# A change to a kernel

A Trainium2 kernel in Tile. Each change is traced through the code before it is run; then its result is given, and at the end why.

## The inputs

From the reference program:

~~~python
kernel_name = 'mk_adj_preln_d2_adj_256_8bd7a6'
def setup_inputs(seed: int = 0):
    np.random.seed(seed)
    _w = jnp.asarray
    def _rec_inputs():
        import jax
        import jax.numpy as jnp
        _gk = jax.random.key(seed)
        x = -0.0002928 + 1 * jax.random.normal(jax.random.fold_in(_gk, 1), (16, 1024, 256), jnp.float32)
        _a = jax.random.bernoulli(jax.random.fold_in(_gk, 2), 0.00390625, (1024, 1024))
        _a = jnp.logical_or(_a, jnp.swapaxes(_a, -1, -2))
        _a = jnp.logical_or(_a, jnp.eye(1024, dtype=bool))
        _af = _a.astype(jnp.float32)
        _af = _af * jax.random.uniform(jax.random.fold_in(_gk, 3), (1024, 1024), jnp.float32, 0.05, 5.06092)
        adj = _af
        return x, adj
    x, adj = _rec_inputs()
    def _L0_gnn_setup():
        import jax, jax.numpy as jnp
        import numpy as np
        HEADS = 4
        key = jax.random.key(seed)
        k1, k2, k3 = jax.random.split(key, 3)
        B, N, C = (16, 1024, 256)
        x = jax.random.normal(k1, (B, N, C), dtype=jnp.float32)
        para = jnp.ones((1, C, 32, 32), dtype=jnp.float32)
        adj = jax.random.normal(k2, (N, N), dtype=jnp.float32)
        kv_w = jax.random.normal(k3, (C, 2 * C), dtype=jnp.float32) * 0.02
        return {'x': x, 'para': para, 'adj': adj, 'kv_w': kv_w}
    _L0_gnn_all = _L0_gnn_setup()
    _L0_gnn_in = {k: v for k, v in _L0_gnn_all.items() if k in ('para', 'kv_w', )}
    del _L0_gnn_all
    def _L1_gnn_setup():
        import jax, jax.numpy as jnp
        import numpy as np
        EPS = 1e-05
        def _batchnorm(x, gamma, beta):
            mu = jnp.mean(x, axis=0)
            var = jnp.var(x, axis=0)
            return (x - mu) * jax.lax.rsqrt(var + EPS) * gamma + beta
        key = jax.random.key(seed)
        ks = jax.random.split(key, 4)
        b, n, d, h, o = (32, 2048, 256, 512, 256)
        features = jax.random.normal(ks[0], (b, n, d), dtype=jnp.float32)
        A = jax.random.uniform(ks[1], (n, n), dtype=jnp.float32)
        lim1 = float(np.sqrt(6.0 / (d + h)))
        W1 = jax.random.uniform(ks[2], (h, d), minval=-lim1, maxval=lim1, dtype=jnp.float32)
        b1 = jnp.zeros((h,), jnp.float32)
        lim2 = float(np.sqrt(6.0 / (h + o)))
        W2 = jax.random.uniform(ks[3], (o, h), minval=-lim2, maxval=lim2, dtype=jnp.float32)
        b2 = jnp.zeros((o,), jnp.float32)
        g1 = jnp.ones((h,), jnp.float32)
        be1 = jnp.zeros((h,), jnp.float32)
        g2 = jnp.ones((o,), jnp.float32)
        be2 = jnp.zeros((o,), jnp.float32)
        return {'features': features, 'A': A, 'W1': W1, 'b1': b1, 'g1': g1, 'be1': be1, 'W2': W2, 'b2': b2, 'g2': g2, 'be2': be2}
    _L1_gnn_all = _L1_gnn_setup()
    _L1_gnn_in = {k: v for k, v in _L1_gnn_all.items() if k in ('W1', 'b1', 'g1', 'be1', 'W2', 'b2', 'g2', 'be2', )}
    del _L1_gnn_all
    return {
        "x": x,
        "adj": adj,
        "L0_gnn_para": _L0_gnn_in["para"],
        "L0_gnn_kv_w": _L0_gnn_in["kv_w"],
        "L1_gnn_W1": _L1_gnn_in["W1"],
        "L1_gnn_b1": _L1_gnn_in["b1"],
        "L1_gnn_g1": _L1_gnn_in["g1"],
        "L1_gnn_be1": _L1_gnn_in["be1"],
        "L1_gnn_W2": _L1_gnn_in["W2"],
        "L1_gnn_b2": _L1_gnn_in["b2"],
        "L1_gnn_g2": _L1_gnn_in["g2"],
        "L1_gnn_be2": _L1_gnn_in["be2"],
    }
~~~

## The kernel

This version passes the check below. Lines that stand in the diff are not repeated here, as marked.

~~~python
import math
from contextlib import ExitStack
import concourse.bass as bass
import concourse.tile as tile
from concourse import mybir
from concourse._compat import with_exitstack
from concourse.masks import make_identity
F32 = mybir.dt.float32
AF = mybir.ActivationFunctionType
ALU = mybir.AluOpType
AX = mybir.AxisListType
PSUM = bass.MemoryType.PSUM
DRAM = bass.MemoryType.DRAM
P = 128
HEADS = 4
EPS = 1e-5
@with_exitstack
def gnn_two_layers_kernel(
    ctx: ExitStack,
    tc: tile.TileContext,
    x: bass.AP,
    adj: bass.AP,
    adj_t: bass.AP,
    para: bass.AP,
    kv_w: bass.AP,
    w1_t: bass.AP,
    w2_t: bass.AP,
    vecs: bass.AP,
    out: bass.AP,
):
    nc = tc.nc
    B, N, C = x.shape
    H1 = w1_t.shape[1]
    NT = N // P
    CC = C // P
    HC = H1 // P
# ... lines 37 to 45 stand in the diff
    dram = ctx.enter_context(tc.tile_pool(name="dram", bufs=1, space=DRAM))
    ident = const.tile([P, P], F32, name="ident")
    make_identity(nc, ident)
    neg_half = const.tile([P, NT], F32, name="neg_half")
    nc.gpsimd.memset(neg_half, -0.5)
    vec = const.tile([P, 18], F32, name="vec")
    nc.sync.dma_start(out=vec, in_=vecs)
    b1, g1, be1 = (vec[:, i * HC : (i + 1) * HC] for i in range(3))
    b2, g2, be2 = (vec[:, 3 * HC + i * CC : 3 * HC + (i + 1) * CC] for i in range(3))
# ... lines 55 to 64 stand in the diff
        nc.gpsimd.tensor_tensor(dst, tmp, neg_half[:, : dst.shape[1]], op=ALU.pow)
    def layers(shifted):
        kind = "s" if shifted else "f"
        st = ExitStack()
        big = st.enter_context(tc.tile_pool(name=f"big_{kind}", bufs=1))
        p1 = st.enter_context(tc.tile_pool(name=f"p1_{kind}", bufs=1))
        p2 = st.enter_context(tc.tile_pool(name=f"p2_{kind}", bufs=2))
        p3 = st.enter_context(tc.tile_pool(name=f"p3_{kind}", bufs=3))
        p4 = st.enter_context(tc.tile_pool(name=f"p4_{kind}", bufs=4))
# ... lines 74 to 91 stand in the diff
            return t
        load_x(0)
        kvw = big.tile([P, CC, 2 * C], F32, name="kvw")
        nc.sync.dma_start(out=kvw, in_=kv_w.rearrange("(k p) j -> p k j", p=P))
# ... lines 96 to 106 stand in the diff
                pt = bank(f"cbp_{name}_{g}")
                for j in range(4):
# ... lines 109 to 198 stand in the diff
                        t = g * (FB // P) + j
# ... lines 200 to 279 stand in the diff
            if b == B - 1:
                parts.sort(key=lambda part: part[1])
            for g, j in parts:
# ... lines 283 to 322 stand in the diff
                    pass
        def shifted_attention(b):
            for hd in range(HEADS):
                k, e = divmod(hd, 2)
                r = slice(e * HD, (e + 1) * HD)
                for t in range(NT):
                    name = f"{b}_{hd}_{t}"
                    sc = ps_sc.tile([P, N], F32, tag="sc", name=f"sc_{name}")
                    for g in range(NH):
                        nc.tensor.matmul(
                            sc[:, g * FB : (g + 1) * FB],
                            qs[b][k][r, t * P : (t + 1) * P],
                            ks[b][k][r, g * FB : (g + 1) * FB],
                            start=True,
                            stop=True,
                        )
                    sm = p2.tile([P, 3], F32, tag="smx", name=f"smx_{name}")
                    nc.vector.tensor_reduce(sm[:, 0:1], sc, AX.X, ALU.max, negate=True)
                    pr = p5.tile([P, N], F32, tag="p", name=f"p_{name}")
                    nc.scalar.activation(
                        pr, sc, AF.Exp, bias=sm[:, 0:1], accum_out=sm[:, 1:2]
                    )
                    nc.vector.reciprocal(sm[:, 2:3], sm[:, 1:2])
                    pt = p5.tile([P, N], F32, tag="p", name=f"pt_{name}")
                    for g in range(NH):
                        tp = bank(f"tp_{name}_{g}")
                        for j in range(FB // P):
                            m = g * (FB // P) + j
                            nc.tensor.transpose(
                                tp[:, j * P : (j + 1) * P], pr[:, m * P : (m + 1) * P], ident
                            )
                        nc.scalar.copy(pt[:, g * FB : (g + 1) * FB], tp)
                    po = bank(f"po_{name}")
                    for m in range(NT):
                        nc.tensor.matmul(
                            po[:, :HD],
                            pt[:, m * P : (m + 1) * P],
                            vs[b][k][:, m, r],
                            start=(m == 0),
                            stop=(m == NT - 1),
                        )
                    dst = xs[b][:, t, hd * HD : (hd + 1) * HD]
                    nc.vector.scalar_tensor_tensor(
                        dst, po[:, :HD], sm[:, 2:3], dst, op0=ALU.mult, op1=ALU.add
                    )
        def scores(b, k, f, g):
            made = []
            for m in (2 * g, 2 * g + 1):
                sc = ps_sc.tile([P, 2, FB], F32, tag="sc", name=f"sc_{b}_{k}_{f}_{m}")
                for e in range(2):
                    r = slice(e * HD, (e + 1) * HD)
                    nc.tensor.matmul(
                        sc[:, e, :],
                        ks[b][k][r, m * P : (m + 1) * P],
                        qs[b][k][r, f * FB : (f + 1) * FB],
                        start=True,
                        stop=True,
                    )
                pr = p5.tile([P, 2, FB], F32, tag="p", name=f"p_{b}_{k}_{f}_{m}")
                nc.scalar.activation(pr, sc, AF.Exp)
                made.append(pr)
            return made
        class Unit:
            def __init__(self, b, k, f):
                self.at = (b, k, f)
                self.name = f"{b}_{k}_{f}"
# ... lines 389 to 395 stand in the diff
                    self.held = None
                else:
                    nc.vector.tensor_add(self.acc, self.acc, pr)
            def values(self, g, prs):
                b, k, f = self.at
                if g == 0:
                    self.o = ps_o.tile([P, FB], F32, tag="o", name=f"o_{self.name}")
                for i, pr in enumerate(prs):
                    m = 2 * g + i
                    for e in range(2):
                        r = slice(e * HD, (e + 1) * HD)
                        nc.tensor.matmul(
                            self.o[r, :],
                            vs[b][k][:, m, r],
                            pr[:, e, :],
                            start=(m == 0),
# ... lines 412 to 472 stand in the diff
                        unit.add(adds.pop(0))
                    if cost is None:
                        break
# ... lines 476 to 499 stand in the diff
        yp = st.enter_context(tc.tile_pool(name=f"yp_{kind}", bufs=1))
        xp = st.enter_context(tc.tile_pool(name=f"xp_{kind}", bufs=5))
        io = st.enter_context(tc.tile_pool(name=f"io_{kind}", bufs=3))
        ps = st.enter_context(tc.tile_pool(name=f"ps_{kind}", bufs=4, space=PSUM))
        def affine(stats, gamma, beta, n, name):
            mv = wp.tile([P, n, 2], F32, name=f"mv_{name}")
            sm = wp.tile([P, 4, n], F32, name=f"sm_{name}")
            for j in range(n):
                nc.vector.bn_aggr(mv[:, j, :], stats[:, j].rearrange("p a s -> p (a s)"))
            s, sh, rstd, tmp = (sm[:, i, :] for i in range(4))
            rsqrt(rstd, mv[:, :, 1], EPS, tmp)
            nc.vector.tensor_mul(s, rstd, gamma)
            nc.vector.tensor_mul(sh, mv[:, :, 0], s)
            nc.vector.tensor_sub(sh, beta, sh)
            return s, sh
        xos = []
        def load_x1():
            b = len(xos)
            pool, tag = (xp, "xo") if b % 8 < 5 else (io, "yin")
            xo = pool.tile([P, NT, C], F32, tag=tag, name=f"xo_{kind}_{b}")
            nc.sync.dma_start(out=xo, in_=x1_d[b])
            xos.append(xo)
        with st:
            w2 = wp.tile([P, HC, C], F32, name="w2")
            nc.sync.dma_start(out=w2, in_=w2_t.rearrange("(k p) c -> p k c", p=P))
            s1, sh1 = affine(stats1, g1, be1, HC, "1")
            y2 = [yp.tile([P, CC, N], F32, name=f"y2_{kind}_{b}") for b in range(B)]
            for i in range(B * NH):
                b, g = divmod(i, NH)
                y = io.tile([P, HC, FB], F32, tag="yin", name=f"yin_{kind}_{i}")
                nc.sync.dma_start(out=y, in_=y1_d[i])
                for j in range(HC):
                    nc.scalar.activation(
                        y[:, j, :],
                        y[:, j, :],
                        AF.Relu,
                        bias=sh1[:, j : j + 1],
                        scale=s1[:, j : j + 1],
                    )
                for k in range(CC):
                    pz = ps.tile([P, FB], F32, tag="pz", name=f"pz_{kind}_{i}_{k}")
                    for j in range(HC):
                        nc.tensor.matmul(
                            pz,
                            w2[:, j, k * P : (k + 1) * P],
                            y[:, j, :],
                            start=(j == 0),
                            stop=(j == HC - 1),
                        )
                    dst = y2[b][:, k, g * FB : (g + 1) * FB]
                    nc.vector.tensor_scalar_add(dst, pz, b2[:, k : k + 1])
                    nc.vector.bn_stats(stats2[:, k, i, :], dst)
                if i % 4 == 3 and len(xos) < 5:
                    load_x1()
                if i == B * NH // 2 and midway is not None:
                    midway(ps.tile([P, FB], F32, tag="pz", name=f"good_{kind}")[:, 0:1])
            s2, sh2 = affine(stats2, g2, be2, CC, "2")
            for b in range(B):
                while len(xos) < min(b + 8, B):
                    load_x1()
                xo = xos[b]
                for k in range(CC):
                    nc.scalar.activation(
                        y2[b][:, k, :],
                        y2[b][:, k, :],
                        AF.Identity,
                        bias=sh2[:, k : k + 1],
                        scale=s2[:, k : k + 1],
                    )
                for g in range(NT // 2):
                    pt = ps.tile([P, 2, C], F32, tag="pz", name=f"pt_{kind}_{b}_{g}")
                    for j in range(2):
                        t = 2 * g + j
                        for k in range(CC):
                            nc.tensor.transpose(
                                pt[:, j, k * P : (k + 1) * P],
                                y2[b][:, k, t * P : (t + 1) * P],
                                ident,
                            )
                    dst = xo[:, 2 * g : 2 * g + 2, :]
                    nc.vector.tensor_add(dst, pt, dst)
                nc.gpsimd.dma_start(out=out[b].rearrange("(t p) c -> p t c", p=P), in_=xo)
    fp = ctx.enter_context(tc.tile_pool(name="fp", bufs=1))
# ... lines 583 to 594 stand in the diff
    again = nc.values_load(bad[0:1, 0:1], min_val=0, max_val=P)
    with tc.If(again > 0):
        layers(True)
        second("s")
def kernel(**inputs):
    import numpy as _np
    import concourse.bacc as _bacc
    from concourse.bass_utils import run_bass_kernel_spmd as _run
    a = {k: _np.asarray(v) for k, v in inputs.items()}
    B, N, C = a["x"].shape
    def columns(v):
        return v.reshape(-1, P).T
    arrays = {
        "x": a["x"],
        "adj": a["adj"],
        "adj_t": a["adj"].T,
        "para": a["L0_gnn_para"].reshape(C, N),
        "kv_w": a["L0_gnn_kv_w"],
        "w1_t": a["L1_gnn_W1"].T,
        "w2_t": a["L1_gnn_W2"].T,
        "vecs": _np.concatenate(
            [columns(a["L1_gnn_" + n]) for n in ("b1", "g1", "be1", "b2", "g2", "be2")], axis=1
        ),
    }
    arrays = {f"in_{k}_dram": _np.ascontiguousarray(v) for k, v in arrays.items()}
    nc = _bacc.Bacc("TRN2", target_bir_lowering=False, num_devices=1)
    args = [
        nc.dram_tensor(k, v.shape, mybir.dt.from_np(v.dtype), kind="ExternalInput").ap()
        for k, v in arrays.items()
    ]
    args.append(nc.dram_tensor("out_0_dram", (B, N, C), F32, kind="ExternalOutput").ap())
    with tile.TileContext(nc) as tc:
        gnn_two_layers_kernel(tc, *args)
    r = _run(nc, [arrays], core_ids=[0])
    return r.results[0]["out_0_dram"]
~~~

## The check

Each version is built for the chip and then run in the instruction-level simulator with its race detector on. The run must end, and the outputs must be finite and agree with the reference within bounds. A version can fail by a data race, a semaphore race, a deadlock, NaN or inf, wrong values, a read of memory that it has not written, or a refusal by the build. The simulator fills memory that was never written with NaN and refuses most reads of bytes that still belong to an earlier tile. Tile gives a tile its slot at its first write; tiles of one tag take their slots in the order in which the code first writes them, while other ready work may be reordered; a deadlock over slots is found when the kernel is built.

## Change 1, to the kernel above

~~~diff
--- before.py
+++ after.py
@@ -37,9 +37,9 @@
     HD = C // HEADS
     FB = 512
     NH = N // FB
-    QW = 256
-    NQ = N // QW
-    TH = NT // 2
+    TH = 2
+    NP = NT // TH
+    HW = P // 2
     NG = NT // 2
     SCALE = (1.0 + 1e-06) / (math.sqrt(HD) + 1e-06)
     const = ctx.enter_context(tc.tile_pool(name="const", bufs=1))
@@ -55,10 +55,11 @@
     stats1 = const.tile([P, HC, B * NH, 6], F32, name="stats1")
     stats2 = const.tile([P, CC, B * NH, 6], F32, name="stats2")
     x1_d = [dram.tile([P, NT, C], F32, name=f"x1_d{b}") for b in range(B)]
+    aht_d = dram.tile([NH, NP, P, TH, FB], F32, name="aht_d")
     y1_d = [dram.tile([P, HC, FB], F32, name=f"y1_d{i}") for i in range(B * NH)]
     UNITS = B * CC * NH
-    seen = const.tile([P, 2, UNITS], F32, name="seen")
-    ones = const.tile([P, HD], F32, name="ones")
+    seen = const.tile([P, UNITS, FB // P, 2], F32, name="seen")
+    ones = const.tile([P, 1], F32, name="ones")
     nc.gpsimd.memset(ones, 1.0)
     def rsqrt(dst, src, add, tmp):
         nc.gpsimd.tensor_scalar_add(tmp, src, add)
@@ -74,18 +75,29 @@
         p5 = st.enter_context(tc.tile_pool(name=f"p5_{kind}", bufs=5))
         ps_sc = st.enter_context(tc.tile_pool(name=f"ps_sc_{kind}", bufs=2, space=PSUM))
         ps_o = st.enter_context(tc.tile_pool(name=f"ps_o_{kind}", bufs=1, space=PSUM))
-        ps_mm = st.enter_context(tc.tile_pool(name=f"ps_mm_{kind}", bufs=3, space=PSUM))
+        ps_t = st.enter_context(tc.tile_pool(name=f"ps_t_{kind}", bufs=1, space=PSUM))
+        ps_mm = st.enter_context(tc.tile_pool(name=f"ps_mm_{kind}", bufs=2, space=PSUM))
         xs, hs, hts, ats, qs, ks, vs = {}, {}, {}, {}, {}, {}, {}
+        csums, cbcs, weighted = {}, {}, {}
+        complete = set()
         def bank(name):
             return ps_mm.tile([P, FB], F32, tag="mm", name=name)
+        def product(dst, left, right, start, stop):
+            for e in range(2):
+                r = slice(e * HW, (e + 1) * HW)
+                nc.tensor.matmul(dst[r], left[:, r], right, start=start, stop=stop)
         def load_x(b):
             xs[b] = p3.tile([P, NT, C], F32, tag="x", name=f"x_{b}")
-            nc.sync.dma_start(out=xs[b], in_=x[b].rearrange("(t p) c -> p t c", p=P))
+            for half in range(2):
+                t = slice(half * NT // 2, (half + 1) * NT // 2)
+                nc.sync.dma_start(
+                    out=xs[b][:, t], in_=x[b].rearrange("(t p) c -> p t c", p=P)[:, t]
+                )
         def load_adj(q, th, name):
-            t = p3.tile([P, TH, QW], F32, tag="adj", name=name)
+            t = p4.tile([P, TH, FB], F32, tag="adj", name=name)
             nc.sync.dma_start(
                 out=t,
-                in_=adj[th * TH * P : (th + 1) * TH * P, q * QW : (q + 1) * QW].rearrange(
+                in_=adj[th * TH * P : (th + 1) * TH * P, q * FB : (q + 1) * FB].rearrange(
                     "(t p) m -> p t m", p=P
                 ),
             )
@@ -96,11 +108,10 @@
         para_sb = big.tile([P, CC, N], F32, name="para_sb")
         nc.sync.dma_start(out=para_sb, in_=para.rearrange("(k p) n -> p k n", p=P))
         w1 = big.tile([P, CC, H1], F32, name="w1")
-        aht = big.tile([P, NT, N], F32, name="aht")
-        rows = big.tile([P, NQ, NT], F32, name="rows")
+        rows = big.tile([P, NH, NT], F32, name="rows")
         def broadcast_row(dst, col, name):
             for g in range(NT // 4):
-                cb = p1.tile([P, 4, P], F32, tag="cb", name=f"cb_{name}_{g}")
+                cb = p2.tile([P, 4, P], F32, tag="cb", name=f"cb_{name}_{g}")
                 nc.vector.tensor_copy(
                     cb, col[:, 4 * g : 4 * g + 4].unsqueeze(2).to_broadcast([P, 4, P])
                 )
@@ -109,90 +120,78 @@
                     nc.tensor.transpose(pt[:, j * P : (j + 1) * P], cb[:, j, :], ident)
                 nc.scalar.copy(dst[:, g * FB : (g + 1) * FB], pt)
                 yield 0.5
-        def graph():
+        def load_adj_t(t, name):
+            tile_ = p4.tile([P, N], F32, tag="adj", name=f"{name}_{t}")
+            nc.sync.dma_start(out=tile_, in_=adj_t[t * P : (t + 1) * P, :])
+            return tile_
+        deg_sm = big.tile([P, 6, NT], F32, name="deg")
+        row, diag, col, deg, tmp_deg, dinv = (deg_sm[:, i, :] for i in range(6))
+        def degrees():
             nc.sync.dma_start(out=w1, in_=w1_t.rearrange("(k p) j -> p k j", p=P))
+            nc.vector.tensor_reduce(row, rows.rearrange("p q t -> p t q"), AX.X, ALU.add)
             for t in range(NT):
-                nc.sync.dma_start(
-                    out=aht[:, t, :], in_=adj_t.rearrange("(t p) n -> p t n", p=P)[:, t, :]
-                )
-            sm = big.tile([P, 6, NT], F32, name="deg")
-            row, diag, col, deg, tmp, dinv = (sm[:, i, :] for i in range(6))
-            nc.vector.tensor_reduce(row, rows.rearrange("p q t -> p t q"), AX.X, ALU.add)
-            yield 0.5
-            for t in range(NT):
-                blk = aht[:, t, t * P : (t + 1) * P]
-                nc.vector.tensor_add(blk, blk, ident)
-                db = p1.tile([P, P], F32, tag="cb", name=f"db_{t}")
-                nc.vector.tensor_mul(db, blk, ident)
+                a = load_adj_t(t, "at1")
+                db = p2.tile([P, P], F32, tag="cb", name=f"db_{t}")
+                nc.vector.tensor_mul(db, a[:, t * P : (t + 1) * P], ident)
                 nc.vector.tensor_reduce(diag[:, t : t + 1], db, AX.X, ALU.add)
-                nc.vector.tensor_reduce(col[:, t : t + 1], aht[:, t, :], AX.X, ALU.add)
-                yield 1.0
+                nc.vector.tensor_reduce(col[:, t : t + 1], a, AX.X, ALU.add)
+                yield 0.0
             nc.vector.tensor_add(deg, col, row)
             nc.vector.tensor_sub(deg, deg, diag)
-            rsqrt(dinv, deg, 1.0, tmp)
-            yield 2.0
+            rsqrt(dinv, deg, 1.0, tmp_deg)
+            yield 0.0
+        def graph():
             dbc = p1.tile([P, N], F32, tag="cbc", name="dbc")
             yield from broadcast_row(dbc, dinv, "deg")
             for t in range(NT):
+                a = load_adj_t(t, "at2")
+                blk = a[:, t * P : (t + 1) * P]
+                nc.vector.tensor_add(blk, blk, ident)
                 nc.vector.scalar_tensor_tensor(
-                    aht[:, t, :], aht[:, t, :], dinv[:, t : t + 1], dbc, op0=ALU.mult, op1=ALU.mult
+                    a, a, dinv[:, t : t + 1], dbc, op0=ALU.mult, op1=ALU.mult
                 )
-                yield 1.0
-        csums = {}
+                for g in range(NH):
+                    nc.gpsimd.dma_start(
+                        out=aht_d[g, t // TH, :, t % TH, :], in_=a[:, g * FB : (g + 1) * FB]
+                    )
+                yield 0.0
         def norm_relu(b, first):
             tag = "a" if first else "b"
             src = xs[b]
             st6 = p2.tile([P, NT, 6], F32, tag="st6", name=f"st6_{tag}_{b}")
             mv = p2.tile([P, NT, 2], F32, tag="mv", name=f"mv_{tag}_{b}")
             sm = p2.tile([P, 3, NT], F32, tag="lnsm", name=f"lnsm_{tag}_{b}")
-            rstd, shift, tmp = (sm[:, i, :] for i in range(3))
-            for t in range(NT):
-                nc.vector.bn_stats(st6[:, t, :], src[:, t, :])
-                nc.vector.bn_aggr(mv[:, t, :], st6[:, t, :])
-            rsqrt(rstd, mv[:, :, 1], EPS, tmp)
-            nc.vector.scalar_tensor_tensor(
-                shift, mv[:, :, 0], -1.0, rstd, op0=ALU.mult, op1=ALU.mult
-            )
             if first:
                 csums[b] = p2.tile([P, NT], F32, tag="csum", name=f"csum_{b}")
-            h = p1.tile([P, NT, C], F32, tag="h", name=f"h_{tag}_{b}")
+            h = p2.tile([P, NT, C], F32, tag="h", name=f"h_{tag}_{b}")
             hs[tag, b] = h
-            for t in range(NT):
-                nc.scalar.activation(
-                    h[:, t, :],
-                    src[:, t, :],
-                    AF.Relu,
-                    bias=shift[:, t : t + 1],
-                    scale=rstd[:, t : t + 1],
-                    accum_out=csums[b][:, t : t + 1] if first else None,
+            for half in range(2):
+                ts = range(half * NT // 2, (half + 1) * NT // 2)
+                sl = slice(ts[0], ts[-1] + 1)
+                rstd, shift, tmp = (sm[:, i, sl] for i in range(3))
+                for t in ts:
+                    nc.vector.bn_stats(st6[:, t, :], src[:, t, :])
+                    nc.vector.bn_aggr(mv[:, t, :], st6[:, t, :])
+                rsqrt(rstd, mv[:, sl, 1], EPS, tmp)
+                nc.vector.scalar_tensor_tensor(
+                    shift, mv[:, sl, 0], -1.0, rstd, op0=ALU.mult, op1=ALU.mult
                 )
-            yield 0.0
-        def queries(b):
-            h, csum = hs["a", b], csums[b]
-            cbc = p1.tile([P, N], F32, tag="cbc", name=f"cbc_{b}")
-            yield from broadcast_row(cbc, csum, f"c{b}")
-            def weights(q, th):
-                a = load_adj(q, th, f"adj_{b}_{q}_{th}")
-                w = p3.tile([P, TH, QW], F32, tag="w", name=f"w_{b}_{q}_{th}")
-                if b == 0:
-                    nc.vector.tensor_reduce(
-                        rows[:, q, th * TH : (th + 1) * TH], a, AX.X, ALU.add
-                    )
-                for t in range(TH):
+                for t in ts:
                     nc.scalar.activation(
-                        w[:, t, :],
-                        cbc[:, q * QW : (q + 1) * QW],
-                        AF.Abs,
-                        bias=csum[:, th * TH + t : th * TH + t + 1],
-                        scale=-1.0,
-                    )
-                nc.scalar.activation(w, w, AF.Tanh, scale=-0.5 / C)
-                nc.vector.scalar_tensor_tensor(w, w, 1.0, a, op0=ALU.add, op1=ALU.mult)
-                return w
-            ws = [weights(0, 0), weights(0, 1)]
-            ht = p1.tile([P, CC, N], F32, tag="ht", name=f"ht_{b}")
-            hts[b] = ht
+                        h[:, t, :],
+                        src[:, t, :],
+                        AF.Relu,
+                        bias=sm[:, 1, t : t + 1],
+                        scale=sm[:, 0, t : t + 1],
+                        accum_out=csums[b][:, t : t + 1] if first else None,
+                    )
+                yield 0.0
+        def transposed(b):
+            h = hs["a", b]
+            hts[b] = []
             for k in range(CC):
+                ht = p3.tile([P, N], F32, tag="ht", name=f"ht_{b}_{k}")
+                hts[b].append(ht)
                 for g in range(NH):
                     pt = bank(f"htp_{b}_{k}_{g}")
                     for j in range(FB // P):
@@ -200,80 +199,120 @@
                         nc.tensor.transpose(
                             pt[:, j * P : (j + 1) * P], h[:, t, k * P : (k + 1) * P], ident
                         )
-                    nc.scalar.copy(ht[:, k, g * FB : (g + 1) * FB], pt)
+                    copy = nc.scalar.copy if g else nc.vector.tensor_copy
+                    copy(ht[:, g * FB : (g + 1) * FB], pt)
                     yield 0.5
+        def weights(b, upto):
+            csum, cbc = csums[b], cbcs[b]
+            made = weighted.setdefault(b, [])
+            while len(made) <= min(upto, NH * NP - 1):
+                q, th = divmod(len(made), NP)
+                a = load_adj(q, th, f"adj_{b}_{q}_{th}")
+                w = p3.tile([P, TH, FB], F32, tag="w", name=f"w_{b}_{q}_{th}")
+                if b == 0:
+                    nc.vector.tensor_reduce(
+                        rows[:, q, th * TH : (th + 1) * TH], a, AX.X, ALU.add
+                    )
+                for t in range(TH):
+                    nc.scalar.activation(
+                        w[:, t, :],
+                        cbc[:, q * FB : (q + 1) * FB],
+                        AF.Abs,
+                        bias=csum[:, th * TH + t : th * TH + t + 1],
+                        scale=-1.0,
+                    )
+                nc.scalar.activation(w, w, AF.Tanh, scale=-0.5 / C)
+                nc.vector.scalar_tensor_tensor(w, w, 1.0, a, op0=ALU.add, op1=ALU.mult)
+                made.append(w)
+        def differences(b):
+            cbcs[b] = p1.tile([P, N], F32, tag="cbc", name=f"cbc_{b}")
+            yield from broadcast_row(cbcs[b], csums[b], f"c{b}")
+            weights(b, 2)
+        def queries(b):
+            h = hs["a", b]
             qs[b] = [p4.tile([P, N], F32, tag="q", name=f"q_{b}_{k}") for k in range(CC)]
-            for q in range(NQ):
-                now, ws = ws, []
-                for k in range(CC):
-                    pg = bank(f"pg_{b}_{q}_{k}")
-                    for t in range(NT):
-                        nc.tensor.matmul(
-                            pg[:, :QW],
-                            h[:, t, k * P : (k + 1) * P],
-                            now[t // TH][:, t % TH, :],
-                            start=(t == 0),
-                            stop=(t == NT - 1),
-                        )
-                    dst = qs[b][k][:, q * QW : (q + 1) * QW]
-                    nc.vector.tensor_mul(dst, pg[:, :QW], para_sb[:, k, q * QW : (q + 1) * QW])
-                    nc.scalar.activation(dst, dst, AF.Relu, scale=SCALE)
-                    if q + 1 < NQ:
-                        ws.append(weights(q + 1, k))
-                    yield 3.5
+            for q in range(NH):
+                cols = slice(q * FB, (q + 1) * FB)
+                pgs = [bank(f"pg_{b}_{q}_{k}") for k in range(CC)]
+                for th in range(NP):
+                    i = q * NP + th
+                    weights(b, i + 2)
+                    for k in range(CC):
+                        for j in range(TH):
+                            t = th * TH + j
+                            product(
+                                pgs[k],
+                                h[:, t, k * P : (k + 1) * P],
+                                weighted[b][i][:, j, :],
+                                t == 0,
+                                t == NT - 1,
+                            )
+                        if th == NP - 1:
+                            dst = qs[b][k][:, cols]
+                            nc.vector.tensor_mul(dst, pgs[k], para_sb[:, k, cols])
+                            nc.scalar.activation(dst, dst, AF.Relu, scale=SCALE)
+                        yield 1.71
         def keys_values(b):
             ht = hts[b]
-            ks[b] = [p3.tile([P, N], F32, tag="k", name=f"k_{b}_{k}") for k in range(CC)]
+            ks[b] = [p4.tile([P, N], F32, tag="k", name=f"k_{b}_{k}") for k in range(CC)]
             for j in range(CC):
                 for g in range(NH):
+                    cols = slice(g * FB, (g + 1) * FB)
                     pk = bank(f"pk_{b}_{j}_{g}")
                     for k in range(CC):
-                        nc.tensor.matmul(
-                            pk,
-                            kvw[:, k, j * P : (j + 1) * P],
-                            ht[:, k, g * FB : (g + 1) * FB],
-                            start=(k == 0),
-                            stop=(k == CC - 1),
-                        )
-                    nc.scalar.copy(ks[b][j][:, g * FB : (g + 1) * FB], pk)
-                    yield 1.75
-            vs[b] = [p3.tile([P, NT, P], F32, tag="v", name=f"v_{b}_{k}") for k in range(CC)]
+                        product(
+                            pk, kvw[:, k, j * P : (j + 1) * P], ht[k][:, cols], k == 0, k == CC - 1
+                        )
+                    nc.scalar.copy(ks[b][j][:, cols], pk)
+                    yield 1.71
+            vs[b] = [p4.tile([P, NT, P], F32, tag="v", name=f"v_{b}_{k}") for k in range(CC)]
             for g in range(NT // 2):
                 pv = bank(f"pv_{b}_{g}").rearrange("p (j c) -> p j c", j=2)
                 for j in range(2):
                     t = 2 * g + j
                     for k in range(CC):
-                        nc.tensor.matmul(
+                        product(
                             pv[:, j, :],
-                            ht[:, k, t * P : (t + 1) * P],
+                            ht[k][:, t * P : (t + 1) * P],
                             kvw[:, k, C : 2 * C],
-                            start=(k == 0),
-                            stop=(k == CC - 1),
+                            k == 0,
+                            k == CC - 1,
                         )
                 for k in range(CC):
                     nc.vector.tensor_copy(
                         vs[b][k][:, 2 * g : 2 * g + 2, :], pv[:, :, k * P : (k + 1) * P]
                     )
-                yield 1.75
+                yield 1.71
         def aggregate(b):
             h = hs["b", b]
-            at = p1.tile([P, NH, CC, FB], F32, tag="ht", name=f"at_{b}")
-            ats[b] = at
+            pieces = []
+            def load(upto):
+                while len(pieces) <= min(upto, NH * NP - 1):
+                    g, th = divmod(len(pieces), NP)
+                    a = p4.tile([P, TH, FB], F32, tag="adj", name=f"aht_{b}_{g}_{th}")
+                    nc.sync.dma_start(out=a, in_=aht_d[g, th])
+                    pieces.append(a)
+            ats[b] = []
             for g in range(NH):
-                for k in range(CC):
-                    pa = bank(f"pa_{b}_{g}_{k}")
-                    for t in range(NT):
-                        nc.tensor.matmul(
-                            pa,
-                            h[:, t, k * P : (k + 1) * P],
-                            aht[:, t, g * FB : (g + 1) * FB],
-                            start=(t == 0),
-                            stop=(t == NT - 1),
-                        )
-                        if t % 4 == 3 and t + 1 < NT:
-                            yield 3.45
-                    nc.vector.tensor_copy(at[:, g, k, :], pa)
-                    yield 3.45
+                at = p3.tile([P, CC, FB], F32, tag="ht", name=f"at_{b}_{g}")
+                ats[b].append(at)
+                pas = [bank(f"pa_{b}_{g}_{k}") for k in range(CC)]
+                for th in range(NP):
+                    i = g * NP + th
+                    load(i + 2)
+                    for k in range(CC):
+                        for j in range(TH):
+                            t = th * TH + j
+                            product(
+                                pas[k],
+                                h[:, t, k * P : (k + 1) * P],
+                                pieces[i][:, j, :],
+                                t == 0,
+                                t == NT - 1,
+                            )
+                        if th == NP - 1:
+                            nc.vector.tensor_copy(at[:, k, :], pas[k])
+                        yield 1.71
         def hidden(b):
             at = ats[b]
             parts = [(g, j) for g in range(NH) for j in range(HC)]
@@ -283,40 +322,54 @@
                 i = b * NH + g
                 py = bank(f"py_{i}_{j}")
                 for k in range(CC):
-                    nc.tensor.matmul(
-                        py,
-                        w1[:, k, j * P : (j + 1) * P],
-                        at[:, g, k, :],
-                        start=(k == 0),
-                        stop=(k == CC - 1),
+                    product(
+                        py, w1[:, k, j * P : (j + 1) * P], at[g][:, k, :], k == 0, k == CC - 1
                     )
                 y = p2.tile([P, FB], F32, tag="y", name=f"y_{i}_{j}")
                 nc.scalar.activation(y, py, AF.Identity, bias=b1[:, j : j + 1])
                 nc.vector.bn_stats(stats1[:, j, i, :], y)
                 nc.gpsimd.dma_start(out=y1_d[i][:, j, :], in_=y)
-                yield 1.75
+                yield 1.71
         def normed(b):
+            halves = norm_relu(b, False)
+            for half in range(2):
+                while (b, half) not in complete:
+                    yield 0.1
+                yield from halves if half else [next(halves)]
             nc.gpsimd.dma_start(out=x1_d[b], in_=xs[b])
-            yield from norm_relu(b, False)
         def load_and_norm(b):
             load_x(b)
             yield 0.0
             yield from norm_relu(b, True)
+        def weave(main, *sides):
+            side = (piece for part in sides for piece in part)
+            for cost in main:
+                yield cost + next(side, 0.0)
+            yield from side
         def background(b):
+            nothing = iter(())
+            more = b + 1 < B
             if b == 0:
-                yield from graph()
-            if b + 1 < B:
-                yield from queries(b + 1)
-            if b > 0:
-                yield from normed(b - 1)
-            if b + 1 < B:
-                yield from keys_values(b + 1)
-            if b > 0:
-                yield from aggregate(b - 1)
+                yield from weave(queries(1), degrees())
+                yield from weave(keys_values(1), graph())
+                yield from load_and_norm(2)
+            else:
+                if more:
+                    yield from weave(queries(b + 1), normed(b - 1))
+                    yield from keys_values(b + 1)
+                else:
+                    yield from normed(b - 1)
+                yield from weave(
+                    aggregate(b - 1), load_and_norm(b + 2) if b + 2 < B else nothing
+                )
+            products = hidden(b - 1) if b > 0 else nothing
+            for _ in range(HC):
+                if b > 0:
+                    yield next(products)
             if b + 2 < B:
-                yield from load_and_norm(b + 2)
-            if b > 0:
-                yield from hidden(b - 1)
+                yield from differences(b + 2)
+                yield from transposed(b + 2)
+            yield from products
         def run(*parts):
             for part in parts:
                 for _ in part:
@@ -389,7 +442,7 @@
                 self.acc = None
             def add(self, pr):
                 if self.acc is None:
-                    self.acc = p1.tile([P, 2, FB], F32, tag="acc", name=f"acc_{self.name}")
+                    self.acc = p2.tile([P, 2, FB], F32, tag="acc", name=f"acc_{self.name}")
                     self.held = pr
                 elif self.held is not None:
                     nc.vector.tensor_add(self.acc, self.held, pr)
@@ -412,61 +465,68 @@
                             stop=(m == NT - 1),
                         )
                 if g == NG - 1:
-                    self.os = p1.tile([P, FB], F32, tag="os", name=f"os_{self.name}")
+                    self.os = p2.tile([P, FB], F32, tag="os", name=f"os_{self.name}")
                     nc.scalar.copy(self.os, self.o)
-            def divide(self):
-                b, k, f = self.at
-                sums = bank(f"sums_{self.name}")
-                for e in range(2):
-                    r = slice(e * HD, (e + 1) * HD)
-                    nc.tensor.matmul(
-                        sums[r, :], ones, self.acc[:, e, :], start=True, stop=True
-                    )
-                inv = p1.tile([P, FB], F32, tag="inv", name=f"inv_{self.name}")
-                nc.vector.reciprocal(inv, sums)
-                nc.vector.tensor_mul(self.os, self.os, inv)
-                u = (b * CC + k) * NH + f
-                nc.vector.tensor_reduce(seen[:, 0, u : u + 1], inv, AX.X, ALU.max)
-                nc.vector.tensor_reduce(seen[:, 1, u : u + 1], inv, AX.X, ALU.min)
             def finish(self):
                 b, k, f = self.at
-                pt = bank(f"ot_{self.name}")
-                for j in range(FB // P):
+                J = FB // P
+                sums = ps_o.tile([P, J, 2], F32, tag="o", name=f"sums_{self.name}")
+                for j in range(J):
+                    for e in range(2):
+                        nc.tensor.matmul(
+                            sums[:, j, e : e + 1],
+                            self.acc[:, e, j * P : (j + 1) * P],
+                            ones,
+                            start=True,
+                            stop=True,
+                        )
+                inv = seen[:, (b * CC + k) * NH + f]
+                nc.vector.reciprocal(inv, sums)
+                pt = ps_t.tile([P, FB], F32, tag="ot", name=f"ot_{self.name}")
+                for j in range(J):
                     nc.tensor.transpose(
                         pt[:, j * P : (j + 1) * P], self.os[:, j * P : (j + 1) * P], ident
                     )
-                dst = xs[b][:, f * (FB // P) : (f + 1) * (FB // P), k * P : (k + 1) * P]
-                nc.vector.tensor_add(dst, pt.rearrange("p (j c) -> p j c", c=P), dst)
-        def attention(first_step):
+                nc.vector.tensor_mul(
+                    self.os.rearrange("p (j e c) -> p j e c", e=2, c=HD),
+                    pt.rearrange("p (j e c) -> p j e c", e=2, c=HD),
+                    inv.unsqueeze(3).to_broadcast([P, J, 2, HD]),
+                )
+                dst = xs[b][:, f * J : (f + 1) * J, k * P : (k + 1) * P]
+                nc.vector.tensor_add(dst, self.os.rearrange("p (j c) -> p j c", c=P), dst)
+                if k == CC - 1:
+                    complete.add((b, f))
+        def attention():
             units = [Unit(b, k, f) for b in range(B) for k in range(CC) for f in range(NH)]
             steps = [(u, g) for u in units for g in range(NG)]
             per_graph = CC * NH * NG
-            before = None
-            bg, done = iter(()), 0.0
-            for s in range(len(steps) + 1):
+            before = ended = None
+            bg, done, total = iter(()), 0.0, 0.0
+            for s in range(len(steps) + 2):
+                adds = []
+                if s < len(steps):
+                    unit, g = steps[s]
+                    b = unit.at[0]
+                    if s % per_graph == 0:
+                        run(bg)
+                        bg, done = background(b), 0.0
+                        total = 41.0 * (b + 1 < B) + 41.0 * (b > 0) + 3.0 * (b + 2 < B)
+                        total -= 12.0 * (b == B - 1)
+                    made = scores(*unit.at, g)
+                    adds = list(made)
+                    due = total * (s % per_graph + 1) / per_graph
+                else:
+                    due += 3.0
+                if ended is not None:
+                    ended.finish()
+                    if (B - 1, ended.at[2]) in complete:
+                        yield
                 ended = None
                 if before is not None:
-                    (unit, g), prs = before
-                    unit.values(g, prs)
-                    if g == NG - 1:
-                        unit.divide()
-                        ended = unit
-                if s == len(steps):
-                    ended.finish()
-                    break
-                unit, g = steps[s]
-                b = unit.at[0]
-                if s % per_graph == 0:
-                    run(bg)
-                    bg, done = background(b), 0.0
-                    total = (27.0 + 14.0 + 3.0) * (b + 1 < B) + (27.6 + 14.0) * (b > 0)
-                    total += 22.0 * (b == 0)
-                prs = scores(*unit.at, g)
-                due = total * (s % per_graph + 1) / per_graph
-                if ended is not None and b == B - 1:
-                    ended.finish()
-                    ended = None
-                adds = list(prs)
+                    (last, g_last), prs = before
+                    last.values(g_last, prs)
+                    if g_last == NG - 1:
+                        ended = last
                 while done < due:
                     cost = next(bg, None)
                     if adds:
@@ -476,24 +536,30 @@
                     done += cost
                 for pr in adds:
                     unit.add(pr)
-                if ended is not None:
-                    ended.finish()
-                before = (steps[s], prs)
+                before = (steps[s], made) if s < len(steps) else None
             run(bg)
         with st:
             if shifted:
                 for b in range(B):
                     if b == 0:
-                        run(norm_relu(0, True), queries(0), graph(), keys_values(0))
+                        run(norm_relu(0, True))
                     else:
-                        run(load_and_norm(b), queries(b), keys_values(b))
+                        run(load_and_norm(b))
+                    run(differences(b), transposed(b), queries(b))
+                    if b == 0:
+                        run(degrees(), graph())
+                    run(keys_values(b))
                     shifted_attention(b)
+                    complete.update((b, half) for half in range(2))
                     run(normed(b), aggregate(b), hidden(b))
             else:
                 with tc.manual_schedule(engines={mybir.EngineType.PE}):
-                    run(norm_relu(0, True), queries(0), keys_values(0), load_and_norm(1))
-                    attention(0)
-                    run(normed(B - 1), aggregate(B - 1), hidden(B - 1))
+                    run(norm_relu(0, True), differences(0), transposed(0), keys_values(0))
+                    run(weave(queries(0), load_and_norm(1)), differences(1), transposed(1))
+                    end = normed(B - 1)
+                    for _ in attention():
+                        next(end)
+                    run(end, aggregate(B - 1), hidden(B - 1))
     def second(kind, midway=None):
         st = ExitStack()
         wp = st.enter_context(tc.tile_pool(name=f"wp_{kind}", bufs=1))
@@ -583,12 +649,13 @@
     bad = fp.tile([1, 1], mybir.dt.int32, name="bad")
     def flag(good):
         ext = fp.tile([P, 4], F32, name="ext")
-        nc.vector.tensor_reduce(ext[:, 0:1], seen[:, 0, :], AX.X, ALU.max)
-        nc.vector.tensor_reduce(ext[:, 1:2], seen[:, 1, :], AX.X, ALU.min)
+        flat = seen.rearrange("p u j e -> p (u j e)")
+        nc.vector.tensor_reduce(ext[:, 0:1], flat, AX.X, ALU.max)
+        nc.vector.tensor_reduce(ext[:, 1:2], flat, AX.X, ALU.min)
         nc.vector.tensor_scalar(ext[:, 0:1], ext[:, 0:1], 1e25, None, op0=ALU.is_le)
         nc.vector.tensor_scalar(ext[:, 1:2], ext[:, 1:2], 1e-30, None, op0=ALU.is_ge)
         nc.vector.tensor_mul(ext[:, 2:3], ext[:, 0:1], ext[:, 1:2])
-        nc.tensor.matmul(good[0:1, :], ext[:, 2:3], ones[:, 0:1], start=True, stop=True)
+        nc.tensor.matmul(good[0:1, :], ext[:, 2:3], ones, start=True, stop=True)
         nc.vector.tensor_scalar(bad, good[0:1, :], -1.0, float(P), op0=ALU.mult, op1=ALU.add)
     layers(False)
     second("f", flag)
~~~

### Trace

**Step 1. Hunks in order.**
- Constants: `TH = 2`, `NP = 4`, `HW = 64`; `QW` and `NQ` are gone.
- `aht_d` is a new DRAM tile, `seen` becomes [128, 64, 4, 2], `ones` becomes [128, 1].
- PSUM: new `ps_t` (1), `ps_mm` goes from 3 to 2. `product` splits a matmul into two 64-column halves. `load_x` issues two DMAs. `adj` moves to `p4`.
- `aht` leaves SBUF. `graph` splits into `degrees` and `graph`, each reloading `adj_t`.
- `norm_relu` works in halves. `queries` splits into `transposed`, `weights`, `differences`, `queries`. `ht` becomes separate `p3` tiles; `k`, `v` move to `p4`.
- `aggregate` streams from `aht_d`. `hidden` uses `product`. `normed` polls `complete`. `weave` and a new `background` order the work.
- `acc`, `os` go to `p2`. `divide` merges into `finish`, which uses tags `o` and `ot`. `attention` becomes a generator.
- The shifted path and `flag` are adapted.

**Step 2. Space.** PSUM: `sc` tiles are 4 KiB, two banks each, two slots make 4; `o` 1, `ot` 1, `mm` 2. That is 8 of 8 banks. SBUF per partition: const about 7.3 KB, `big` 16.6 KB, `p1` 4 KB, `p2` about 37.6 KB (`h` 16384, `acc` 8192, `cb`, `y` and `os` 4096 each, small ones 768), `p3` 49152, `p4` 65536, `p5` 20480. The sum is close to 196 KiB against roughly 208 KiB usable, so it fits.

**Step 3. Does `product` damage accumulation bits?** Half e=0 writes partitions 0–63, e=1 writes 64–127. The Trainium skill's PSUM page says a first matmul clears bits over the bank times the quadrants written, so the halves clear different quadrants. For `pv[:, j, :]`, both k of j=0 finish before j=1 starts. The clear then hits only a group that accumulates no more. `pgs[0]` and `pgs[1]` are open together but in different banks. The halves are column tiles at full K, which may share a bank on disjoint partitions.

**Step 4. Can two `mm` banks deadlock?** `queries` and `aggregate` hold two banks across yields. Their woven sides are `degrees`, `normed` and `load_and_norm`, none of which calls `bank`. `graph` calls it through `broadcast_row`, but is woven with `keys_values`, which fills and drains each bank before its yield. `finish` takes `ps_o` and `ps_t`. No third request falls while two are open.

**Step 5. The single `o` slot.** Take a unit whose g=3 is scored at step s. At s+1 `values(3)` writes `o` and copies it to `os`. At s+2 `ended.finish()` writes `sums`, and only afterwards does `values` for the next unit's g=0 write a new `o`. The order is o, sums, o, each drained before the next. `acc` is complete because step s empties `adds` before ending.

**Step 6. `finish` arithmetic.** `acc[:, e, jP:(j+1)P]` as stationary and `ones` as moving give a [128, 1] key sum with queries on partitions. `inv = seen[:, (b * CC + k) * NH + f]` is [128, 4, 2] and its last index is 63. `pt` is [query, (j, e, c)], so the broadcast over 64 channels matches the head. The multiply has one PSUM input, and `os` is written after the transposes read it. `reciprocal` covers all of `sums`, and all 8 columns are written.

**Step 7. Is `complete` honest?** Units run k outer, f inner; the pair (b, f) is added at k=1, after k=0 added its channels. f=0 covers t=0..3, exactly half 0 of `norm_relu`. For `background(b)`, half 1 of b−1 completes at step 1 of b. At step 0 the poll yields 0.1 or is carried by queries, so `done` reaches `due` and the loop ends. For b=15, `total` is 29, about 1.8 a step, hence some eighteen polls and no endless loop. `attention` yields exactly twice, at (15,0) and (15,1); each `next(end)` runs one half. The `x1_d` store follows both.

**Step 8. Tag rotation.**
- `x`, 3 slots: x_{b+2} is loaded woven with `aggregate(b-1)`, after `normed(b-1)` is exhausted and stored x_{b-1}.
- `h`, 2 slots: background(1) reads a_2, writes b_0 over a_1, then a_3 over a_2 once `queries(2)` is done. At the end b_14 replaces a_15 and b_15 replaces b_13, all after last readers.
- `q`, `k`, `v`, 4 slots: index b+1 replaces b−1. The last `values` of b−1 is emitted at step 0 of b, before the new generator runs.
- `ht`, 3 slots: at_0, at_1, ht_{b+2,0}, ht_{b+2,1}. The last needs at_0 free. `for _ in range(HC)` advances `hidden` four times, and unsorted `parts` puts g=0, j=0..3 first. The sort applies only to b=15, where nothing follows. This suspicion was the sharpest and those lines close it.

**Step 9. `w`, `adj`, `cbc`, `p`.** `differences` makes w_0..w_2. At i=1 `weights(b, 3)` needs w_0, read by the products of i=0 already emitted. At i=7 the bound `min(upto, 7)` stops it. `aggregate` keeps at most four pieces for four slots: piece 4 is loaded at i=2, after piece 0's matmuls. `cbc_1` is last read in `queries(1)`, before `dbc`; `cbc_2` follows `graph`. `p` has at most four live tiles in five slots.

**Step 10. Graph values.** The old degree was (col+1) + row − (diag+1); the new one is col + row − diag, equal. `rows[:, q, 2th:2th+2]` is filled for q 0..1, th 0..3 by `queries(0)`, before `degrees`. `graph` writes `aht_d[g, t // TH, :, t % TH, :]`; t=5 goes to th=2, slot 1, read as `t = th * TH + j` = 5. All 16 writes are emitted in background(0), the first read is in `aggregate(0)` in background(1). The DRAM tile comes from a pool, so its write-to-read dependency is tracked with a completion wait. `w1` is loaded in `degrees`, before `hidden(0)`.

**Step 11. `norm_relu` slices.** The halves are 0:4 and 4:8. `rsqrt` uses `neg_half[:, :4]`. Bias `sm[:, 1, t]` and scale `sm[:, 0, t]` name shift and rstd. `csum` columns are all written before `differences`.

**Step 12. `flag` and shifted path.** `seen` is fully written by 64 units. Each partition gives 1 if in bounds, the matmul counts 128, and `bad` is 0. The shifted path marks `complete` before `normed`, and uses at most two banks live.

**Step 13. Weighing.** Nothing found fails. The riskiest new access is `ht_{b+2}_1` taking at_0's slot under manual PE order; `for _ in range(HC)` before `transposed(b + 2)` closes it. Next comes the `aht_d` round trip, closed by matching indices and tracking. The remaining doubt lies in builder handling of the 4-D broadcast multiply, whose `inv` dims merge to a simple pattern. The forecast is that this version passes.

Verdict before the run: it passes the check (chance of passing: 88 in 100).

### Result

The version passed the check. It also gave the right result on a Trainium2 chip.

## Why change 1 passed

A near version deadlocked:

~~~text
DeadlockException: Deadlock detected!
Tile x_3_1683 (needed by I-1684, InstDMACopy from kernel.py::92) is waiting for a slot of tag 'x' of pool 'p3_f' (bufs=3); all of that tag's slots are held by x_0_157, x_1_350, x_2_1178.
Tile cb_c2_0_1219 (needed by I-1220, InstTensorCopy from kernel.py::114) is waiting for a slot of tag 'cb' of pool 'p2_f' (bufs=2); all of that tag's slots are held by cb_deg_0_807, cb_deg_1_842.
Tile cbp_deg_0_809 (needed by I-810, InstMatmult from kernel.py::119) is waiting for a slot of tag 'mm' of pool 'ps_mm_f' (bufs=2); all of that tag's slots are held by pg_1_1_0_752, pg_1_1_1_753.
[cut]
~~~

From that version to this one (the hunks that bear on the fault; 4 others are left out):

~~~diff
--- before.py
+++ after.py
@@ -120,15 +121,15 @@
                 nc.scalar.copy(dst[:, g * FB : (g + 1) * FB], pt)
                 yield 0.5
-        def graph():
+        def load_adj_t(t, name):
+            tile_ = p4.tile([P, N], F32, tag="adj", name=f"{name}_{t}")
+            nc.sync.dma_start(out=tile_, in_=adj_t[t * P : (t + 1) * P, :])
+            return tile_
+        deg_sm = big.tile([P, 6, NT], F32, name="deg")
+        row, diag, col, deg, tmp_deg, dinv = (deg_sm[:, i, :] for i in range(6))
+        def degrees():
             nc.sync.dma_start(out=w1, in_=w1_t.rearrange("(k p) j -> p k j", p=P))
-            def load(t, name):
-                tile_ = p4.tile([P, N], F32, tag="adj", name=f"{name}_{t}")
-                nc.sync.dma_start(out=tile_, in_=adj_t[t * P : (t + 1) * P, :])
-                return tile_
-            sm = big.tile([P, 6, NT], F32, name="deg")
-            row, diag, col, deg, tmp, dinv = (sm[:, i, :] for i in range(6))
             nc.vector.tensor_reduce(row, rows.rearrange("p q t -> p t q"), AX.X, ALU.add)
             for t in range(NT):
-                a = load(t, "at1")
+                a = load_adj_t(t, "at1")
                 db = p2.tile([P, P], F32, tag="cb", name=f"db_{t}")
                 nc.vector.tensor_mul(db, a[:, t * P : (t + 1) * P], ident)
@@ -138,10 +139,11 @@
             nc.vector.tensor_add(deg, col, row)
             nc.vector.tensor_sub(deg, deg, diag)
-            rsqrt(dinv, deg, 1.0, tmp)
+            rsqrt(dinv, deg, 1.0, tmp_deg)
             yield 0.0
+        def graph():
             dbc = p1.tile([P, N], F32, tag="cbc", name="dbc")
             yield from broadcast_row(dbc, dinv, "deg")
             for t in range(NT):
-                a = load(t, "at2")
+                a = load_adj_t(t, "at2")
                 blk = a[:, t * P : (t + 1) * P]
                 nc.vector.tensor_add(blk, blk, ident)
@@ -330,5 +332,9 @@
                 yield 1.71
         def normed(b):
-            yield from norm_relu(b, False)
+            halves = norm_relu(b, False)
+            for half in range(2):
+                while (b, half) not in complete:
+                    yield 0.1
+                yield from halves if half else [next(halves)]
             nc.gpsimd.dma_start(out=x1_d[b], in_=xs[b])
         def load_and_norm(b):
@@ -345,6 +351,6 @@
             more = b + 1 < B
             if b == 0:
-                yield from weave(queries(1), graph())
-                yield from keys_values(1)
+                yield from weave(queries(1), degrees())
+                yield from weave(keys_values(1), graph())
                 yield from load_and_norm(2)
             else:
@@ -490,4 +495,6 @@
                 dst = xs[b][:, f * J : (f + 1) * J, k * P : (k + 1) * P]
                 nc.vector.tensor_add(dst, self.os.rearrange("p (j c) -> p j c", c=P), dst)
+                if k == CC - 1:
+                    complete.add((b, f))
         def attention():
             units = [Unit(b, k, f) for b in range(B) for k in range(CC) for f in range(NH)]
~~~

The place most easily broken is the two-slot `mm` tag. `queries` opens `pgs` for both k and holds them over all four `th` trips, yielding inside.

In the near version `weave(queries(1), graph())` let a side ask for a third bank. `graph` yields nine times over degrees, so its tenth piece reaches `broadcast_row`. The tenth piece of `queries(1)` is q=1, th=0, k=1, with `pg_1_1_0` and `pg_1_1_1` open. The message says exactly this: `cbp_deg_0` waits for `mm`, held by those two. Their remaining matmuls come later in code, and PE is under `tc.manual_schedule`, so neither can move. The `x_3` and `cb_c2_0` waits are likely consequences.

Now only `degrees()` is woven with `queries(1)`, and it never calls `bank`. `graph()` goes with `keys_values(1)`, which drains each bank before yielding. The same move puts `dbc` after the last read of `cbc_1` in the one `cbc` slot.

The near version likely had a second fault, which no run shows; if its `attention` loop, not printed here, ran in the same order, `normed(b - 1)` would read the second half of `xs[b - 1]` at step 0, before the last `finish()` at step 1. The poll on `complete`, filled in `finish`, prevents it. The slot rule comes from the code, the statement of the check and the message.

The trace in hindsight. The forecast was right. Step 4 decided it: two banks stay open across yields, the woven sides of `queries` and `aggregate` call no `bank`, and `graph` is woven with `keys_values`. Step 9 closes the `cbc` order and step 7 the `complete` order. One detail of step 10 is inexact: `queries(0)` does not fill all of `rows`, since the first three pieces are reduced by `weights(b, 2)` in `differences(0)`; all of them still come before `degrees`. Recounted: space is about 196 KiB; 16 writes to `aht_d`; 29/16 is about 1.8, some eighteen polls. Step 13 ranks the `ht` slot as riskiest, while the near run shows the `mm` banks were the tighter place. The result settles its doubt about the broadcast multiply.

To carry over. When generators are woven and one holds every slot of a PSUM tag across its yields, list each tile the other can request at that trip. Also check that nothing it reads is written only by code emitted later.
